# A change to a kernel

A Trainium2 kernel in raw Bass for eight cores. Each change is traced through the code before it is run; then its result is given, and at the end why.

## The inputs

The reference program's inputs, by name, type and shape, before any split over the cores:

~~~text
L0_attn_x: float32 [8, 2048, 1024]
L0_attn_fwd_a_logit: float32 [1024]
L0_attn_fwd_Wx: float32 [1024, 1024]
L0_attn_fwd_bx: float32 [1024]
L0_attn_fwd_Wgx: float32 [1024, 1024]
L0_attn_fwd_bgx: float32 [1024]
L0_attn_fwd_Wga: float32 [1024, 1024]
L0_attn_fwd_bga: float32 [1024]
L0_attn_fwd_Wo: float32 [1024, 1024]
L0_attn_fwd_bo: float32 [1024]
L0_attn_bwd_a_logit: float32 [1024]
L0_attn_bwd_Wx: float32 [1024, 1024]
L0_attn_bwd_bx: float32 [1024]
L0_attn_bwd_Wgx: float32 [1024, 1024]
L0_attn_bwd_bgx: float32 [1024]
L0_attn_bwd_Wga: float32 [1024, 1024]
L0_attn_bwd_bga: float32 [1024]
L0_attn_bwd_Wo: float32 [1024, 1024]
L0_attn_bwd_bo: float32 [1024]
L0_attn_ld_W: float32 [1024, 1024]
L0_attn_ld_b: float32 [1024]
L0_ffn_weights: float32 [1024, 1024]
L0_ffn_scale: float32 [1024]
L0_ffn_bias: float32 [1024]
~~~

## The kernel

This version passes the check below.

~~~python
import numpy as np
import concourse.bass as bass
import concourse.mybir as mybir
from concourse.bass_utils import run_bass_kernel_spmd
F32 = mybir.dt.float32
BF16 = mybir.dt.bfloat16
AF = mybir.ActivationFunctionType
ALU = mybir.AluOpType
D = 1024
S = 2048
B = 8
CH = 8
NT = 4
EPS = 1e-5
VEC_NAMES = ["af", "ab", "bxf", "bxb", "bgxf", "bgxb", "bgaf", "bgab",
             "bof", "bob"]
VCOL = {n: i * 8 for i, n in enumerate(VEC_NAMES)}
W_NAMES = ["Wxf", "Wxb", "Wgxf", "Wgxb", "Wgaf", "Wgab", "Wof", "Wob", "Wld", "Wffn"]
PLAN = []
for q in range(4):
    PLAN += [("L", 4 * q), ("L", 4 * q + 1), ("L", 4 * q + 2)]
    if q < 3:
        PLAN += [("T", 4 * q, 0), ("L", 4 * q + 3)]
        for g in range(4):
            PLAN += [("W", q + 1, 2 * g), ("T", 4 * q + g, 1), ("W", q + 1, 2 * g + 1), ("F", 4 * q + g)]
            PLAN += [("T", 4 * q + g + 1, 0)] * (g < 3)
LAST = list(range(12, 16))
PLAN += [("T", 12, None), ("L", 15), ("T", 13, None), ("F", 12), ("T", 14, None), ("F", 13), ("T", 15, None),
         ("F", 14), ("F", 15)]
PLAN_ACT = list(PLAN)
for i in range(1, len(PLAN)):
    if PLAN[i][0] == "T" and PLAN[i][1] < 12 and PLAN[i - 1][0] != "L":
        PLAN_ACT[i - 1], PLAN_ACT[i] = PLAN[i], PLAN[i - 1]
def build_program():
    nc = bass.Bass("TRN2", target_bir_lowering=False)
    x_hbm = nc.dram_tensor("x", [128, 4 * 4096], F32, kind="ExternalInput")
    xt_hbm = nc.dram_tensor("xt", [S, D], F32, kind="ExternalInput")
    rows_hbm = nc.dram_tensor("rows", [3, D], F32, kind="ExternalInput")
    w_hbm = {}
    for wn in W_NAMES:
        w_hbm[wn] = nc.dram_tensor(wn, [128, CH * D], F32, kind="ExternalInput")
    vecs_hbm = nc.dram_tensor("vecs", [128, 8 * len(VEC_NAMES)], F32, kind="ExternalInput")
    out_hbm = nc.dram_tensor("out", [S, D], F32, kind="ExternalOutput")
    A1 = nc.alloc_sbuf_tensor("A1", [128, 16384], BF16)
    A2 = nc.alloc_sbuf_tensor("A2", [128, 16384], BF16)
    A3 = nc.alloc_sbuf_tensor("A3", [128, 16384], BF16)
    A4 = nc.alloc_sbuf_tensor("A4", [128, 16384], BF16)
    A5 = nc.alloc_sbuf_tensor("A5", [128, 16384], BF16)
    SL = nc.alloc_sbuf_tensor("SL", [128, 4096], BF16)
    WO = nc.alloc_sbuf_tensor("WO", [128, 16384], BF16)
    ldb_sb = nc.alloc_sbuf_tensor("ldb_sb", [128, 1024], F32)
    unit_sb = nc.alloc_sbuf_tensor("unit_sb", [128, 128], BF16)
    wt_sb = nc.alloc_sbuf_tensor("wt_sb", [128, 512], F32)
    stat_sb = nc.alloc_sbuf_tensor("stat_sb", [128, 2 * 16 * 5], F32)
    vecs_sb = nc.alloc_sbuf_tensor("vecs_sb", [128, 8 * len(VEC_NAMES)], F32)
    dvec_sb = nc.alloc_sbuf_tensor("dvec_sb", [128, 48], F32)
    ps = nc.alloc_psum_tensor("ps", [128, 4096], F32)
    def f32v(arena, byte_off, n):
        return arena.ap()[:, byte_off // 2: byte_off // 2 + 2 * n].bitcast(F32)
    def vcol(nm, o):
        return vecs_sb[:, VCOL[nm] + o: VCOL[nm] + o + 1]
    def bank(b, n=1):
        return ps.ap()[:, b * 512:(b + n) * 512]
    def wtile(base_ap, o, k):
        return base_ap[:, o * 1024 + k * 128: o * 1024 + (k + 1) * 128]
    def slab(wn, o):
        return w_hbm[wn].ap()[:, o * 1024:(o + 1) * 1024]
    def pair(ap2):
        return ap2.rearrange("p (c t) -> p c t", c=2)
    eps_ap = dvec_sb[:, 40:41]
    xp_ap = [f32v(A5, 4096 * i, 1024) for i in range(8)]
    xg3 = A1.ap().rearrange("p (k t) -> p k t", k=CH)
    gx_ap = [f32v(A4, 0, 2048), f32v(A5, 0, 2048)]
    ga_ap = [f32v(A4, 8192, 2048), f32v(A5, 8192, 2048)]
    ab_ap = [f32v(A4, 16384, 2048), f32v(A5, 16384, 2048)]
    slab_ap = [SL.ap()[:, i * 1024:(i + 1) * 1024] for i in range(4)]
    wof, wob = WO.ap()[:, 0:8192], WO.ap()[:, 8192:16384]
    wld = A3.ap()[:, 0:8192]
    def rowslab(base, k):
        return base[:, k * 1024:(k + 1) * 1024]
    def wsg(k):
        return (A4 if k < 4 else A5).ap()[:, 12288 + (k % 4) * 1024: 12288 + (k % 4 + 1) * 1024]
    def xf(i):
        return f32v(SL, (i % 2) * 4096, 1024) if i in (2, 3) else f32v(A4, (i % 2) * 4096, 1024)
    def g2(k):
        return A5.ap()[:, k * 512:(k + 1) * 512]
    def xr(t):
        return f32v(A4, 8192 + (t % 4) * 4096, 1024)
    def x1(t):
        base = A5.ap()[:, 4096:8192] if t < 12 else A2.ap()[:, 0:4096]
        return base[:, (t % 4) * 1024:(t % 4 + 1) * 1024]
    def x1t(q):
        base = A5.ap()[:, 8192:12288] if q < 3 else A2.ap()[:, 4096:8192]
        return base.rearrange("p (k t) -> p k t", k=CH)
    def ff(t):
        if t >= 12:
            return f32v(A1, (t - 12) * 4096, 1024)
        return f32v(SL, (t % 4) * 4096, 1024) if t % 4 < 2 else f32v(A3, 8192 + (t % 4) * 4096, 1024)
    fsc_row, fbi_row = f32v(A3, 24576, 1024), f32v(A3, 28672, 1024)
    def stat(norm, t, j):
        c = (norm * 16 + t) * 5 + j
        return stat_sb[:, c:c + 1]
    def tokens(hbm, t):
        return hbm.ap()[t * 128:(t + 1) * 128, :]
    TILES = [it for it in PLAN if it[0] in ("L", "F")]
    def tile_pair(it):
        return bank(4 + 2 * (TILES.index(it) % 2), 2)
    def turn_bank(t, h):
        return bank(3) if t < 12 else bank(2 * (t % 2), 2)
    def wbank(q, o):
        return bank(o if q == 0 else (8 * q + o) % 3)
    sem = nc.alloc_semaphore
    d_vecs = sem("d_vecs")
    d_xp = [sem(f"d_xp{i}") for i in range(8)]
    d_xp0b = sem("d_xp0b")
    d_wx = [sem(f"d_wx{i}") for i in range(16)]
    d_slab = [sem(f"d_slab{i}") for i in range(4)]
    d_wo = [sem(f"d_wo{i}") for i in range(16)]
    d_wld = [sem(f"d_wld{i}") for i in range(8)]
    d_wt = sem("d_wt")
    d_xf = [sem(f"d_xf{i}") for i in range(4)]
    d_xr = [sem(f"d_xr{i}") for i in range(4)]
    d_rows = [sem(f"d_rows{i}") for i in range(3)]
    d_out = [sem(f"d_out{i}") for i in range(4)]
    d_last = [sem(f"d_last{i}") for i in range(len(LAST))]
    s_const = sem("s_const")
    s_ae = sem("s_ae")
    s_dvec = sem("s_dvec")
    s_warm = sem("s_warm")
    s_gelu = sem("s_gelu")
    s_p2 = sem("s_p2")
    s_xb = sem("s_xb")
    s_gx = sem("s_gx")
    s_ga = sem("s_ga")
    s_sig = sem("s_sig")
    s_a = sem("s_a")
    s_asq = sem("s_asq")
    s_t = sem("s_t")
    s_gxx = sem("s_gxx")
    s_xin = sem("s_xin")
    s_scan = sem("s_scan")
    s_sgn = sem("s_sgn")
    s_rows = sem("s_rows")
    s_wo = sem("s_wo")
    s_u = sem("s_u")
    s_g2 = sem("s_g2")
    s_xx = sem("s_xx")
    s_ld = sem("s_ld")
    s_r1 = sem("s_r1")
    s_sq1 = sem("s_sq1")
    s_m1 = sem("s_m1")
    s_var1 = sem("s_var1")
    s_ln1 = sem("s_ln1")
    s_rstd1 = sem("s_rstd1")
    s_x1 = sem("s_x1")
    s_unit = sem("s_unit")
    s_turn = sem("s_turn")
    s_x1t = sem("s_x1t")
    s_turn_end = sem("s_turn_end")
    s_x1t_end = sem("s_x1t_end")
    s_ff = sem("s_ff")
    s_fs = sem("s_fs")
    s_fb = sem("s_fb")
    s_rl = sem("s_rl")
    s_r2 = sem("s_r2")
    s_sq2 = sem("s_sq2")
    s_m2 = sem("s_m2")
    s_var2 = sem("s_var2")
    s_ln2 = sem("s_ln2")
    s_rstd2 = sem("s_rstd2")
    s_nm2 = sem("s_nm2")
    s_o = sem("s_o")
    s_mean_end = sem("s_mean_end")
    s_nm14 = sem("s_nm14")
    s_o14 = sem("s_o14")
    s_o_dve = sem("s_o_dve")
    def store(e, t):
        e.wait_ge(s_o, t + 1)
        e.dma_start(tokens(out_hbm, t), ff(t)).then_inc(d_out[t % 4], 16)
    def load_xf(e, i):
        if i in (2, 3):
            e.wait_ge(s_gx, 16)
            e.wait_ge(s_ga, 16)
        if i >= 4:
            e.wait_ge(s_u, 2 * i - 6 if i < 6 else 2 * i - 2)
        e.dma_start(xf(i), x_hbm.ap()[:, i * 1024:(i + 1) * 1024]).then_inc(d_xf[i if i < 4 else i % 2], 16)
    def load_xr(e, t):
        e.dma_start(xr(t), tokens(xt_hbm, t)).then_inc(d_xr[t % 4], 16)
    def sync_program(e):
        x0 = x_hbm.ap()[:, 0:1024]
        e.dma_start(xp_ap[0][:, 0:512], x0[:, 0:512]).then_inc(d_xp[0], 16)
        e.dma_start(xp_ap[0][:, 512:1024], x0[:, 512:1024]).then_inc(d_xp0b, 16)
        for j in range(1, 16):
            if j == 4:
                e.wait_ge(d_wx[5], 16)
            if j >= 8:
                e.wait_ge(s_gelu, j - 6)
            e.dma_start(xp_ap[j % 8], x_hbm.ap()[:, j * 1024:(j + 1) * 1024]).then_inc(d_xp[j % 8], 16)
        e.dma_start(ldb_sb[:], row(0)).then_inc(d_rows[0], 16)
        for n in range(16):
            if n > 0:
                e.wait_ge(s_sgn, n)
            e.dma_start(wt_sb[:], w_hbm["Wffn"].ap()[:, n * 512:(n + 1) * 512]).then_inc(d_wt, 16)
        e.wait_ge(s_scan, 15)
        for i in range(4):
            load_xf(e, i)
        load_xr(e, 0)
        e.wait_ge(d_wld[4], 16)
        for t in range(1, 4):
            load_xr(e, t)
        load_xf(e, 4)
        load_xf(e, 5)
        e.wait_ge(s_gxx, 16)
        e.dma_start(fsc_row, row(1)).then_inc(d_rows[1], 16)
        e.dma_start(fbi_row, row(2)).then_inc(d_rows[2], 16)
        for t in range(16):
            e.wait_ge(s_x1, t + 1)
            if t < 12:
                load_xr(e, t + 4)
            if t % 4 == 3:
                for i in range(t + 3, min(t + 7, 16)):
                    load_xf(e, i)
        for t, s_applied, n in ((12, s_o_dve, 1), (13, s_o_dve, 2), (15, s_o_dve, 3), (14, s_o14, 1)):
            e.wait_ge(s_applied, n)
            e.dma_start(tokens(out_hbm, t), ff(t)).then_inc(d_last[t - LAST[0]], 16)
        for i in range(len(LAST)):
            e.wait_ge(d_last[i], 16)
    def row(j):
        return bass.AP(rows_hbm, j * D, [[0, 128], [1, D]])
    def gpsimd_program(e):
        e.memset(unit_sb[:], 1.0).then_inc(s_unit, 1)
        e.wait_ge(s_unit, 1)
        e.affine_select(out=unit_sb[:], in_=unit_sb[:], pattern=[[1, 128]], compare_op=ALU.is_equal, fill=0.0,
                        base=0, channel_multiplier=-1).then_inc(s_unit, 1)
        for k in range(CH):
            e.dma_start(A4.ap()[:, k * 1024:(k + 1) * 1024], slab("Wxf", k)).then_inc(d_wx[k], 16)
        e.wait_ge(d_xp[5], 32)
        for oc in range(CH):
            e.dma_start(A4.ap()[:, 8192 + oc * 1024: 8192 + (oc + 1) * 1024], slab("Wxb", oc)
                        ).then_inc(d_wx[8 + oc], 16)
        for n in range(16):
            o = n % CH
            names = ("Wgxf", "Wgaf") if n < 8 else ("Wgxb", "Wgab")
            if n >= 2:
                e.wait_ge(s_gx, n - 1)
            e.dma_start(slab_ap[n % 2], slab(names[0], o)).then_inc(d_slab[n % 2], 16)
            if n >= 2:
                e.wait_ge(s_ga, n - 1)
            e.dma_start(slab_ap[2 + n % 2], slab(names[1], o)).then_inc(d_slab[2 + n % 2], 16)
            e.dma_start(WO.ap()[:, n * 1024:(n + 1) * 1024], slab("Wof" if n < 8 else "Wob", o)
                        ).then_inc(d_wo[n], 16)
        e.wait_ge(s_ga, 16)
        e.wait_ge(s_gxx, 12)
        for k in range(CH):
            e.dma_start(rowslab(wld, k), slab("Wld", k)).then_inc(d_wld[k], 16)
        for t in range(LAST[0]):
            store(e, t)
        for i in range(4):
            e.wait_ge(d_out[i], 48)
    def tensor_program(e):
        def fwd(q, o, k):
            return e.matmul(bank(o), A4.ap()[:, k * 1024 + o * 128: k * 1024 + (o + 1) * 128],
                            A1.ap()[:, k * 2048 + q * 512: k * 2048 + (q + 1) * 512],
                            start=k == 0, stop=k == CH - 1)
        for k in range(6):
            e.wait_ge(s_gelu, [1, 2, 3, 3, 4, 4][k])
            e.wait_ge(d_wx[k], 16)
            for o in range(CH):
                fwd(0, o, k)
        e.wait_ge(s_gelu, 5)
        for o in range(CH):
            for k in range(6, CH):
                if o == 0:
                    e.wait_ge(d_wx[k], 16)
                mm = fwd(0, o, k)
            mm.then_inc(s_p2, 1)
        for k in range(6):
            if k % 2 == 0:
                e.wait_ge(s_gelu, 6 + k // 2)
            for o in range(4):
                if k == 0:
                    e.wait_ge(s_xb, o + 1)
                fwd(1, o, k)
        e.wait_ge(s_gelu, 9)
        for o in range(4):
            for k in range(6, CH):
                mm = fwd(1, o, k)
            mm.then_inc(s_p2, 1)
        for q in range(1, 4):
            for o in range(4 if q == 1 else 0, CH):
                e.wait_ge(s_xb, 8 * (q - 1) + o + 1)
                for k in range(CH):
                    if o == 0 and k % 2 == 0:
                        e.wait_ge(s_gelu, 4 * q + k // 2 + 2)
                    mm = fwd(q, o, k)
                mm.then_inc(s_p2, 1)
        for o in range(CH):
            e.wait_ge(d_wx[8 + o], 16)
            for q in range(4):
                u = 32 + 4 * o + q
                e.wait_ge(s_xb, u - 7)
                for k in range(CH):
                    mm = e.matmul(bank(u % 8), wtile(A4.ap()[:, 8192:16384], o, k),
                                  A1.ap()[:, k * 2048 + q * 512: k * 2048 + (q + 1) * 512],
                                  start=k == 0, stop=k == CH - 1)
                mm.then_inc(s_p2, 1)
        for n in range(16):
            xb = A2 if n < CH else A3
            for g in range(2):
                if n == 0:
                    e.wait_ge(s_xb, 60 + 4 * g)
                else:
                    e.wait_ge(s_sig, 2 * (n - 1) + g + 1)
                e.wait_ge(d_slab[2 * g + n % 2], 16 * (n // 2 + 1))
                for k in range(CH):
                    for t in range(NT):
                        mm = e.matmul(bank(4 * g + t), slab_ap[2 * g + n % 2][:, k * 128:(k + 1) * 128],
                                      xb.ap()[:, k * 2048 + t * 512: k * 2048 + (t + 1) * 512],
                                      start=k == 0, stop=k == CH - 1)
                mm.then_inc(s_ga if g else s_gx, 1)
        def hcol(arena, q, k):
            return arena.ap()[:, k * 2048 + q * 512: k * 2048 + (q + 1) * 512]
        e.wait_ge(s_scan, 8)
        for o in range(CH):
            e.wait_ge(s_sig, 31 + o // 4)
            e.wait_ge(d_wo[o], 16)
            for k in range(CH):
                e.matmul(bank(o), wtile(wof, o, k), hcol(A1, 0, k), start=k == 0, stop=False)
        for o in range(CH):
            e.wait_ge(d_wo[8 + o], 16)
            for k in range(CH):
                if o == 0:
                    e.wait_ge(s_scan, 8 + k + 1)
                mm = e.matmul(bank(o), wtile(wob, o, k), hcol(A2, 0, k), start=False, stop=k == CH - 1)
            mm.then_inc(s_wo, 1)
        def pair_free(it):
            i = TILES.index(it)
            if i < 2:
                e.wait_ge(s_g2, 6 + 2 * i)
            else:
                before = TILES[i - 2]
                e.wait_ge(s_r1 if before[0] == "L" else s_fs, before[1] + 1)
        def tile_matmuls(it, lhs, rhs, k):
            for h in range(2):
                mm = e.matmul(tile_pair(it)[:, h * 512:(h + 1) * 512], lhs, rhs[:, h * 512:(h + 1) * 512],
                              start=k == 0, stop=k == CH - 1)
            return mm
        for it in PLAN:
            if it[0] == "W":
                q, o = it[1], it[2]
                e.wait_ge(s_g2, 8 * q + o - 2 if (q, o) >= (1, 3) else 3)
                for k in range(CH):
                    e.matmul(wbank(q, o), wtile(wof, o, k), hcol(A1, q, k), start=k == 0, stop=False)
                for k in range(CH):
                    mm = e.matmul(wbank(q, o), wtile(wob, o, k), hcol(A2, q, k), start=False, stop=k == CH - 1)
                mm.then_inc(s_wo, 1)
            elif it[0] == "L":
                t = it[1]
                q, c = t // 4, (t % 4) * 128
                pair_free(it)
                for k in range(CH):
                    if c == 0:
                        e.wait_ge(s_g2, 8 * q + k + 1)
                    if t == 0:
                        e.wait_ge(d_wld[k], 16)
                    mm = tile_matmuls(it, g2(k)[:, c:c + 128], rowslab(wld, k), k)
                mm.then_inc(s_ld, 1)
            elif it[0] == "T":
                t, h = it[1], it[2]
                n = 2 * t + (h or 0)
                if it == ("T", 0, 0):
                    e.wait_ge(s_unit, 2)
                    e.wait_ge(s_g2, 4)
                if h == 0 or t >= 12:
                    e.wait_ge(s_x1, t + 1)
                if 0 < n < 24:
                    e.wait_ge(s_x1t, n)
                if t in (12, 13):
                    e.wait_ge(s_g2, 32)
                    e.wait_ge(s_x1t, 24)
                if t >= 14:
                    e.wait_ge(s_x1t_end, t - 13)
                for k in range(CH) if h is None else range(4 * h, 4 * h + 4):
                    c = k if h is None else k - 4 * h
                    mm = e.matmul(turn_bank(t, h)[:, c * 128:(c + 1) * 128], x1(t)[:, k * 128:(k + 1) * 128],
                                  unit_sb[:], start=True, stop=True)
                mm.then_inc(s_turn if t < 12 else s_turn_end, 1)
            else:
                t = it[1]
                q, c = t // 4, (t % 4) * 128
                pair_free(it)
                if t < 12:
                    e.wait_ge(s_x1t, 2 * t + 2)
                else:
                    e.wait_ge(s_x1t_end, t - 11)
                if t == 0:
                    e.wait_ge(s_sgn, 16)
                for k in range(CH):
                    mm = tile_matmuls(it, x1t(q)[:, k, c:c + 128], wsg(k), k)
                mm.then_inc(s_ff, 1)
    def scalar_program(e):
        e.dma_start(vecs_sb[:], vecs_hbm.ap()).then_inc(d_vecs, 16)
        e.wait_ge(s_const, 3)
        e.activation(dvec_sb[:, 43:44], dvec_sb[:, 42:43], AF.Gelu_apprx_tanh).then_inc(s_warm, 1)
        e.wait_ge(d_xp[0], 16)
        e.activation(xg3[:, 0, 0:512], xp_ap[0][:, 0:512], AF.Gelu_apprx_tanh).then_inc(s_gelu, 1)
        e.wait_ge(d_xp0b, 16)
        e.activation(xg3[:, 1, 0:512], xp_ap[0][:, 512:1024], AF.Gelu_apprx_tanh).then_inc(s_gelu, 1)
        for j in range(1, 16):
            q, c = j // 4, 2 * (j % 4)
            e.wait_ge(d_xp[j % 8], 16 * (j // 8 + 1))
            e.activation(xg3[:, c:c + 2, q * 512:(q + 1) * 512], pair(xp_ap[j % 8]), AF.Gelu_apprx_tanh
                         ).then_inc(s_gelu, 1)
        e.wait_ge(d_vecs, 16)
        e.activation(dvec_sb[:, 0:8], vecs_sb[:, VCOL["af"]:VCOL["af"] + 8], AF.Sigmoid).then_inc(s_ae, 1)
        e.activation(dvec_sb[:, 8:16], vecs_sb[:, VCOL["ab"]:VCOL["ab"] + 8], AF.Sigmoid).then_inc(s_ae, 1)
        for n in range(16):
            o, p = n % CH, n % 2
            e.wait_ge(s_gx, n + 1)
            if n >= 2:
                e.wait_ge(s_scan, n - 1)
            e.activation(gx_ap[p], bank(0, 4), AF.Sigmoid, bias=vcol("bgxf" if n < CH else "bgxb", o)
                         ).then_inc(s_sig, 1)
            e.wait_ge(s_ga, n + 1)
            e.activation(ga_ap[p], bank(4, 4), AF.Sigmoid, bias=vcol("bgaf" if n < CH else "bgab", o)
                         ).then_inc(s_sig, 1)
            e.wait_ge(s_a, n + 1)
            e.activation(ga_ap[p], ab_ap[p], AF.Square).then_inc(s_asq, 1)
            e.wait_ge(s_asq, n + 1)
            e.activation(ga_ap[p], ga_ap[p], AF.Sqrt, bias=1.0, scale=-1.0).then_inc(s_t, 1)
        def gelu_u(q, o):
            if q > 0 and o == 0:
                e.wait_ge(s_ld, 4 * q)
            e.wait_ge(s_u, 8 * q + o + 1)
            e.activation(g2(o), wbank(q, o), AF.Gelu_apprx_tanh, bias=dvec_sb[:, 16 + o:17 + o]
                         ).then_inc(s_g2, 1)
        def turned(t, h):
            e.wait_ge(s_turn, 2 * t + h + 1)
            if h == 0 and t >= 4:
                e.wait_ge(s_ff, t - 3)
            e.activation(x1t(t // 4)[:, 4 * h:4 * h + 4, (t % 4) * 128:(t % 4 + 1) * 128],
                         turn_bank(t, h).rearrange("p (k t) -> p k t", k=4), AF.Identity).then_inc(s_x1t, 1)
        def turned_end(t):
            e.wait_ge(s_turn_end, t - 11)
            e.activation(x1t(3)[:, :, (t % 4) * 128:(t % 4 + 1) * 128],
                         turn_bank(t, None).rearrange("p (k t) -> p k t", k=CH), AF.Identity).then_inc(s_x1t_end, 1)
        def square1(t):
            e.wait_ge(s_r1, t + 1)
            if 4 <= t < 12:
                e.wait_ge(s_sq2, t - 3)
            if t >= 12:
                e.wait_ge(s_wo, 32)
            e.activation(x1(t), xr(t), AF.Square, scale=1.0 / 32, accum_out=stat(0, t, 1)).then_inc(s_sq1, 1)
        def rstd1(t):
            e.wait_ge(s_var1, t + 1)
            e.activation(stat(0, t, 4), stat(0, t, 3), AF.Ln, bias=eps_ap, scale=-1.0).then_inc(s_ln1, 1)
            e.wait_ge(s_ln1, t + 1)
            e.activation(stat(0, t, 4), stat(0, t, 4), AF.Exp, scale=-0.5).then_inc(s_rstd1, 1)
        def relu(t):
            e.wait_ge(s_fb, t + 1)
            e.activation(ff(t), ff(t), AF.Relu).then_inc(s_rl, 1)
        def square2(t):
            e.wait_ge(s_r2, t + 1)
            e.activation(x1(t), ff(t), AF.Square, bias=dvec_sb[:, 41:42], scale=1.0 / 32,
                         accum_out=stat(1, t, 1)).then_inc(s_sq2, 1)
        def rstd2(t):
            e.wait_ge(s_var2, t + 1)
            e.activation(stat(1, t, 4), stat(1, t, 3), AF.Ln, bias=eps_ap, scale=-1.0).then_inc(s_ln2, 1)
            e.wait_ge(s_ln2, t + 1)
            e.activation(stat(1, t, 4), stat(1, t, 4), AF.Exp, scale=-0.5).then_inc(s_rstd2, 1)
        def apply2(t):
            if t == 14:
                e.wait_ge(s_nm14, 1)
            else:
                e.wait_ge(s_nm2, t + 1)
            e.activation(ff(t), ff(t), AF.Identity, bias=stat(1, t, 2), scale=stat(1, t, 4)
                         ).then_inc(s_o14 if t == 14 else s_o, 1)
        for o in range(CH):
            gelu_u(0, o)
        owed = None
        for it in PLAN_ACT:
            t = it[1]
            if it[0] == "W":
                q, o = it[1], it[2]
                gelu_u(q, o)
                if owed is not None:
                    square2(owed)
                    owed = None
                if o == 7:
                    for i in range(4 * q - 4, 4 * q - 1):
                        rstd2(i)
            elif it[0] == "T":
                if t < 12:
                    turned(t, it[2])
            elif it[0] == "L":
                if t == 15:
                    turned_end(13)
                square1(t)
                if owed is not None:
                    square2(owed)
                    owed = None
                if t == 14:
                    turned_end(12)
                if t >= 4 and t % 4 < 2 and t != 13:
                    apply2(t - 3)
                rstd1(t)
                if t >= 4 and t % 4 == 2:
                    rstd2(t - 3)
                if t in (7, 11):
                    apply2(t - 4)
            elif t not in LAST:
                if t % 4 == 3:
                    apply2(t - 3)
                relu(t)
                owed = t
        apply2(10)
        turned_end(14)
        relu(12)
        apply2(11)
        turned_end(15)
        relu(13)
        square2(12)
        relu(14)
        square2(13)
        rstd2(12)
        relu(15)
        rstd2(13)
        square2(14)
        square2(15)
        rstd2(14)
        rstd2(15)
        apply2(14)
    def vector_program(e):
        e.memset(eps_ap, EPS).then_inc(s_const, 1)
        e.memset(dvec_sb[:, 41:42], -100.0 / 32).then_inc(s_const, 1)
        e.memset(dvec_sb[:, 42:43], 0.0).then_inc(s_const, 1)
        e.wait_ge(d_vecs, 16)
        e.tensor_add(dvec_sb[:, 16:24], vecs_sb[:, VCOL["bof"]:VCOL["bof"] + 8],
                     vecs_sb[:, VCOL["bob"]:VCOL["bob"] + 8]).then_inc(s_dvec, 1)
        e.wait_ge(s_dvec, 1)
        e.tensor_scalar_mul(dvec_sb[:, 16:24], dvec_sb[:, 16:24], 0.5).then_inc(s_dvec, 1)
        e.wait_ge(s_dvec, 2)
        e.wait_ge(s_const, 3)
        for u in range(64):
            if u < 32:
                xb, q, o, bias = A2, u // 8, u % 8, "bxf"
            else:
                xb, q, o, bias = A3, u % 4, (u - 32) // 4, "bxb"
            e.wait_ge(s_p2, u + 1)
            e.tensor_scalar_add(xb.ap()[:, o * 2048 + q * 512: o * 2048 + (q + 1) * 512], bank(u % 8),
                                vcol(bias, o)).then_inc(s_xb, 1)
        e.wait_ge(s_xb, 64)
        e.wait_ge(s_ae, 2)
        for n in range(16):
            d, o, p = n // CH, n % CH, n % 2
            e.wait_ge(s_sig, 2 * n + 2)
            if n >= 2:
                e.wait_ge(s_scan, n - 1)
            e.tensor_single_scalar(ab_ap[p], ga_ap[p], dvec_sb[:, 8 * d + o: 8 * d + o + 1], ALU.mult
                                   ).then_inc(s_a, 1)
            e.tensor_mul(gx_ap[p], gx_ap[p], (A2 if d == 0 else A3).ap()[:, o * 2048:(o + 1) * 2048]
                         ).then_inc(s_gxx, 1)
            e.wait_ge(d_wt, 16 * (n + 1))
            e.tensor_scalar(wsg(n // 2)[:, (n % 2) * 512:(n % 2 + 1) * 512], wt_sb[:], 0.0, 0.5,
                            ALU.is_ge, ALU.subtract).then_inc(s_sgn, 1)
            e.wait_ge(s_gxx, n + 1)
            e.wait_ge(s_t, n + 1)
            e.tensor_mul(gx_ap[p], gx_ap[p], ga_ap[p]).then_inc(s_xin, 1)
            e.wait_ge(s_xin, n + 1)
            hv = (A1 if d == 0 else A2).ap()[:, o * 2048:(o + 1) * 2048]
            if d == 0:
                e.tensor_tensor_scan(hv, ab_ap[p], gx_ap[p], 0.0, ALU.mult, ALU.add).then_inc(s_scan, 1)
            else:
                e.tensor_tensor_scan(hv[:, ::-1], ab_ap[p][:, ::-1], gx_ap[p][:, ::-1], 0.0,
                                     ALU.mult, ALU.add).then_inc(s_scan, 1)
        def mix(q, o):
            i = 4 * q + o // 2
            e.wait_ge(s_wo, 8 * q + o + 1)
            e.wait_ge(d_xf[i if i < 4 else i % 2], 16 if i < 4 else 16 * (i // 2))
            b = wbank(q, o)
            e.scalar_tensor_tensor(b, b, 0.5, xf(i)[:, (o % 2) * 512:(o % 2 + 1) * 512], ALU.mult, ALU.add
                                   ).then_inc(s_u, 1)
        def residual(t):
            e.wait_ge(d_xr[t % 4], 16 * (t // 4 + 1))
            e.scalar_tensor_tensor(xr(t), xr(t), 2.0, ldb_sb[:], ALU.mult, ALU.add).then_inc(s_xx, 1)
        def res1(t):
            e.wait_ge(s_xx, t + 1)
            e.wait_ge(s_ld, t + 1)
            e.scalar_tensor_tensor(xr(t), tile_pair(("L", t)), 1.0, xr(t), ALU.mult, ALU.add,
                                   accum_out=stat(0, t, 0)).then_inc(s_r1, 1)
        def mean1(t):
            e.wait_ge(s_r1, t + 1)
            e.tensor_scalar_mul(stat(0, t, 2), stat(0, t, 0), 1.0 / D).then_inc(s_m1, 1)
        def var1(t):
            e.wait_ge(s_sq1, t + 1)
            e.wait_ge(s_m1, t + 1)
            e.scalar_tensor_tensor(stat(0, t, 3), stat(0, t, 2), stat(0, t, 2), stat(0, t, 1),
                                   ALU.mult, ALU.subtract).then_inc(s_var1, 1)
        def apply1(t):
            e.wait_ge(s_rstd1, t + 1)
            e.tensor_scalar(x1(t), xr(t), stat(0, t, 2), stat(0, t, 4), ALU.subtract, ALU.mult).then_inc(s_x1, 1)
        def scaled(t):
            e.wait_ge(s_ff, t + 1)
            if 4 <= t < 12:
                e.wait_ge(d_out[t % 4], 16 * (t // 4))
            e.tensor_tensor(ff(t), tile_pair(("F", t)), fsc_row, ALU.mult).then_inc(s_fs, 1)
        def biased(t):
            e.wait_ge(s_fs, t + 1)
            e.tensor_tensor(ff(t), ff(t), fbi_row, ALU.add).then_inc(s_fb, 1)
        def res2(t):
            e.wait_ge(s_rl, t + 1)
            e.scalar_tensor_tensor(ff(t), ff(t), 200.0, x1(t), ALU.min, ALU.add, accum_out=stat(1, t, 0)
                                   ).then_inc(s_r2, 1)
        def mean2(t):
            e.wait_ge(s_r2, t + 1)
            e.tensor_scalar(stat(1, t, 2), stat(1, t, 0), 1.0 / D, -100.0, ALU.mult, ALU.add).then_inc(s_m2, 1)
            if t in (12, 13, 15):
                e.wait_ge(s_m2, t + 1)
                e.tensor_scalar_mul(stat(1, t, 0), stat(1, t, 0), 1.0 / D).then_inc(s_mean_end, 1)
        def var2(t):
            e.wait_ge(s_sq2, t + 1)
            e.wait_ge(s_m2, t + 1)
            e.scalar_tensor_tensor(stat(1, t, 3), stat(1, t, 2), stat(1, t, 2), stat(1, t, 1),
                                   ALU.mult, ALU.subtract).then_inc(s_var2, 1)
        def nmean2(t):
            e.wait_ge(s_rstd2, t + 1)
            e.scalar_tensor_tensor(stat(1, t, 2), stat(1, t, 0), -1.0 / D, stat(1, t, 4), ALU.mult, ALU.mult
                                   ).then_inc(s_nm2, 1)
        def rows_ready():
            e.wait_ge(d_rows[1], 16)
            e.tensor_scalar_mul(fsc_row, fsc_row, 2.0).then_inc(s_rows, 1)
            e.wait_ge(d_rows[2], 16)
            e.tensor_scalar_add(fbi_row, fbi_row, 100.0).then_inc(s_rows, 1)
            e.wait_ge(s_rows, 2)
        for o in range(CH):
            mix(0, o)
        e.wait_ge(d_rows[0], 16)
        residual(0)
        owed = None
        for it in PLAN:
            t = it[1]
            if it[0] == "W":
                q, o = it[1], it[2]
                mix(q, o)
                if owed is not None:
                    res2(owed)
                    mean2(owed)
                    owed = None
                if o % 2 == 1:
                    residual(4 * q + o // 2)
                if o == 7:
                    for i in range(4 * q - 4, 4 * q - 1):
                        var2(i)
            elif it[0] == "L":
                res1(t)
                if t % 4 > 0:
                    apply1(t - 1)
                if owed is not None:
                    res2(owed)
                    mean2(owed)
                    owed = None
                if t >= 4 and t % 4 == 1:
                    var2(t - 2)
                mean1(t)
                if t < 3:
                    residual(t + 1)
                var1(t)
                if t % 4 == 3:
                    if t >= 4:
                        nmean2(t - 4)
                    apply1(t)
                if t == 3:
                    rows_ready()
            elif it[0] == "F" and t not in LAST:
                scaled(t)
                if t % 4 == 3:
                    for i in range(t - 3, t):
                        nmean2(i)
                biased(t)
                owed = t
        def apply2(t, n):
            e.wait_ge(s_rstd2, t + 1)
            e.wait_ge(s_mean_end, n)
            e.tensor_scalar(ff(t), ff(t), stat(1, t, 0), stat(1, t, 4), ALU.subtract, ALU.mult).then_inc(s_o_dve, 1)
        scaled(12)
        biased(12)
        scaled(13)
        biased(13)
        res2(12)
        mean2(12)
        scaled(14)
        biased(14)
        var2(12)
        res2(13)
        mean2(13)
        scaled(15)
        biased(15)
        var2(13)
        res2(14)
        mean2(14)
        res2(15)
        mean2(15)
        apply2(12, 1)
        var2(14)
        apply2(13, 2)
        var2(15)
        e.wait_ge(s_rstd2, 15)
        e.scalar_tensor_tensor(stat(1, 14, 2), stat(1, 14, 0), -1.0 / D, stat(1, 14, 4), ALU.mult, ALU.mult
                               ).then_inc(s_nm14, 1)
        apply2(15, 3)
    with nc.Block() as block:
        @block.tensor
        def _(e):
            tensor_program(e)
        @block.vector
        def _(e):
            vector_program(e)
        @block.scalar
        def _(e):
            scalar_program(e)
        @block.sync
        def _(e):
            sync_program(e)
        @block.gpsimd
        def _(e):
            gpsimd_program(e)
    nc.finalize()
    return nc
_NC_CACHE = {}
def _blocked(w):
    return np.ascontiguousarray(
        w.reshape(8, 128, 8, 128).transpose(1, 2, 0, 3).reshape(128, 8192))
def _by_rows(w):
    return np.ascontiguousarray(w.reshape(8, 128, 1024).transpose(1, 0, 2).reshape(128, 8192))
def kernel(L0_attn_x, L0_attn_fwd_a_logit, L0_attn_fwd_Wx, L0_attn_fwd_bx,
           L0_attn_fwd_Wgx, L0_attn_fwd_bgx, L0_attn_fwd_Wga, L0_attn_fwd_bga,
           L0_attn_fwd_Wo, L0_attn_fwd_bo, L0_attn_bwd_a_logit, L0_attn_bwd_Wx,
           L0_attn_bwd_bx, L0_attn_bwd_Wgx, L0_attn_bwd_bgx, L0_attn_bwd_Wga,
           L0_attn_bwd_bga, L0_attn_bwd_Wo, L0_attn_bwd_bo, L0_attn_ld_W,
           L0_attn_ld_b, L0_ffn_weights, L0_ffn_scale, L0_ffn_bias):
    x = np.asarray(L0_attn_x, dtype=np.float32)
    assert x.shape == (B, S, D)
    if "nc" not in _NC_CACHE:
        _NC_CACHE["nc"] = build_program()
    nc = _NC_CACHE["nc"]
    wmap = {
        "Wxf": _by_rows(np.asarray(L0_attn_fwd_Wx, np.float32)),
        "Wxb": _blocked(np.asarray(L0_attn_bwd_Wx, np.float32)),
        "Wgxf": _blocked(np.asarray(L0_attn_fwd_Wgx, np.float32)),
        "Wgxb": _blocked(np.asarray(L0_attn_bwd_Wgx, np.float32)),
        "Wgaf": _blocked(np.asarray(L0_attn_fwd_Wga, np.float32)),
        "Wgab": _blocked(np.asarray(L0_attn_bwd_Wga, np.float32)),
        "Wof": _blocked(np.asarray(L0_attn_fwd_Wo, np.float32)),
        "Wob": _blocked(np.asarray(L0_attn_bwd_Wo, np.float32)),
        "Wld": _by_rows(np.asarray(L0_attn_ld_W, np.float32)),
        "Wffn": _by_rows(np.ascontiguousarray(np.asarray(L0_ffn_weights, np.float32).T)),
    }
    vecs = np.zeros((128, 8 * len(VEC_NAMES)), np.float32)
    rows = np.stack([np.asarray(v, np.float32) for v in (L0_attn_ld_b, L0_ffn_scale, L0_ffn_bias)])
    vv = {
        "af": L0_attn_fwd_a_logit, "ab": L0_attn_bwd_a_logit,
        "bxf": L0_attn_fwd_bx, "bxb": L0_attn_bwd_bx,
        "bgxf": L0_attn_fwd_bgx, "bgxb": L0_attn_bwd_bgx,
        "bgaf": L0_attn_fwd_bga, "bgab": L0_attn_bwd_bga,
        "bof": L0_attn_fwd_bo, "bob": L0_attn_bwd_bo,
    }
    for nm, v in vv.items():
        vecs[:, VCOL[nm]:VCOL[nm] + 8] = np.asarray(v, np.float32).reshape(8, 128).T
    in_maps = []
    for b in range(B):
        m = {"x": np.ascontiguousarray(x[b].reshape(4, 512, 8, 128).transpose(3, 0, 2, 1).reshape(128, 16384)),
             "xt": x[b], "rows": rows, "vecs": vecs}
        m.update(wmap)
        in_maps.append(m)
    res = run_bass_kernel_spmd(nc, in_maps, core_ids=list(range(B)))
    out = np.empty((B, S, D), np.float32)
    for b in range(B):
        out[b] = np.asarray(res.results[b]["out"]).reshape(S, D)
    return out
~~~

## The check

Each version is built for the chip and then run in the instruction-level simulator with its race detector on. The run must end, and the outputs must be finite and agree with the reference within bounds. A version can fail by a data race, a semaphore race, a deadlock, NaN or inf, wrong values, a read of memory that it has not written, or a refusal by the build. The simulator fills memory that was never written with NaN and refuses most reads of bytes that still belong to an earlier tile.

## Change 1, to the kernel above

~~~diff
--- before.py
+++ after.py
@@ -31,6 +31,7 @@
 for i in range(1, len(PLAN)):
     if PLAN[i][0] == "T" and PLAN[i][1] < 12 and PLAN[i - 1][0] != "L":
         PLAN_ACT[i - 1], PLAN_ACT[i] = PLAN[i], PLAN[i - 1]
+XORD = [(0, 0), (1, 0), (0, 1), (0, 2), (0, 3), (1, 1), (1, 2), (1, 3)] + [(q, c) for q in (2, 3) for c in range(4)]
 def build_program():
     nc = bass.Bass("TRN2", target_bir_lowering=False)
     x_hbm = nc.dram_tensor("x", [128, 4 * 4096], F32, kind="ExternalInput")
@@ -76,6 +77,10 @@
     slab_ap = [SL.ap()[:, i * 1024:(i + 1) * 1024] for i in range(4)]
     wof, wob = WO.ap()[:, 0:8192], WO.ap()[:, 8192:16384]
     wld = A3.ap()[:, 0:8192]
+    def part(q, o):
+        return f32v(WO, (8 * q + o) * 2048, 512)
+    def wst(k):
+        return f32v(A3, k * 4096, 1024)
     def rowslab(base, k):
         return base[:, k * 1024:(k + 1) * 1024]
     def wsg(k):
@@ -128,6 +133,10 @@
     s_dvec = sem("s_dvec")
     s_warm = sem("s_warm")
     s_gelu = sem("s_gelu")
+    s_wx = sem("s_wx")
+    s_part = sem("s_part")
+    s_part_dve = sem("s_part_dve")
+    s_part_act = sem("s_part_act")
     s_p2 = sem("s_p2")
     s_xb = sem("s_xb")
     s_gx = sem("s_gx")
@@ -187,15 +196,26 @@
     def load_xr(e, t):
         e.dma_start(xr(t), tokens(xt_hbm, t)).then_inc(d_xr[t % 4], 16)
     def sync_program(e):
+        def load_x(j):
+            q, c = XORD[j]
+            n = 4 * q + c
+            e.dma_start(xp_ap[j % 8], x_hbm.ap()[:, n * 1024:(n + 1) * 1024]).then_inc(d_xp[j % 8], 16)
+        def load_wx(k):
+            e.dma_start(wst(k), slab("Wxf", k)).then_inc(d_wx[k], 16)
         x0 = x_hbm.ap()[:, 0:1024]
         e.dma_start(xp_ap[0][:, 0:512], x0[:, 0:512]).then_inc(d_xp[0], 16)
+        load_wx(0)
         e.dma_start(xp_ap[0][:, 512:1024], x0[:, 512:1024]).then_inc(d_xp0b, 16)
-        for j in range(1, 16):
-            if j == 4:
-                e.wait_ge(d_wx[5], 16)
+        load_wx(1)
+        load_x(1)
+        for j in range(2, 5):
+            load_wx(2 * j - 2)
+            load_x(j)
+            load_wx(2 * j - 1)
+        for j in range(5, 16):
             if j >= 8:
                 e.wait_ge(s_gelu, j - 6)
-            e.dma_start(xp_ap[j % 8], x_hbm.ap()[:, j * 1024:(j + 1) * 1024]).then_inc(d_xp[j % 8], 16)
+            load_x(j)
         e.dma_start(ldb_sb[:], row(0)).then_inc(d_rows[0], 16)
         for n in range(16):
             if n > 0:
@@ -232,8 +252,6 @@
         e.wait_ge(s_unit, 1)
         e.affine_select(out=unit_sb[:], in_=unit_sb[:], pattern=[[1, 128]], compare_op=ALU.is_equal, fill=0.0,
                         base=0, channel_multiplier=-1).then_inc(s_unit, 1)
-        for k in range(CH):
-            e.dma_start(A4.ap()[:, k * 1024:(k + 1) * 1024], slab("Wxf", k)).then_inc(d_wx[k], 16)
         e.wait_ge(d_xp[5], 32)
         for oc in range(CH):
             e.dma_start(A4.ap()[:, 8192 + oc * 1024: 8192 + (oc + 1) * 1024], slab("Wxb", oc)
@@ -247,6 +265,8 @@
             if n >= 2:
                 e.wait_ge(s_ga, n - 1)
             e.dma_start(slab_ap[2 + n % 2], slab(names[1], o)).then_inc(d_slab[2 + n % 2], 16)
+            if n == 0:
+                e.wait_ge(s_xb, 16)
             e.dma_start(WO.ap()[:, n * 1024:(n + 1) * 1024], slab("Wof" if n < 8 else "Wob", o)
                         ).then_inc(d_wo[n], 16)
         e.wait_ge(s_ga, 16)
@@ -261,33 +281,50 @@
         def fwd(q, o, k):
             return e.matmul(bank(o), A4.ap()[:, k * 1024 + o * 128: k * 1024 + (o + 1) * 128],
                             A1.ap()[:, k * 2048 + q * 512: k * 2048 + (q + 1) * 512],
-                            start=k == 0, stop=k == CH - 1)
-        for k in range(6):
-            e.wait_ge(s_gelu, [1, 2, 3, 3, 4, 4][k])
-            e.wait_ge(d_wx[k], 16)
+                            start=k == 0 or (k == 2 and q < 2), stop=k == CH - 1 or (k == 1 and q < 2))
+        def part_out(n, o):
+            e.wait_ge(s_part_act if o % 2 else s_part_dve, 4 * n + o // 2 + 1)
+        for k in range(2):
+            e.wait_ge(s_gelu, k + 1)
+            e.wait_ge(s_wx, k + 1)
             for o in range(CH):
+                mm = fwd(0, o, k)
+                if k == 1:
+                    mm.then_inc(s_part, 1)
+        e.wait_ge(s_gelu, 3)
+        for o in range(CH):
+            part_out(0, o)
+            fwd(1, o, 0)
+            fwd(1, o, 1).then_inc(s_part, 1)
+        for k in range(2, 6):
+            e.wait_ge(s_gelu, 3 + k // 2)
+            e.wait_ge(s_wx, k + 1)
+            for o in range(CH):
+                if k == 2:
+                    part_out(1, o)
                 fwd(0, o, k)
-        e.wait_ge(s_gelu, 5)
+        e.wait_ge(s_gelu, 6)
         for o in range(CH):
             for k in range(6, CH):
                 if o == 0:
-                    e.wait_ge(d_wx[k], 16)
+                    e.wait_ge(s_wx, k + 1)
                 mm = fwd(0, o, k)
             mm.then_inc(s_p2, 1)
-        for k in range(6):
-            if k % 2 == 0:
-                e.wait_ge(s_gelu, 6 + k // 2)
+        for k in range(2, 6):
+            e.wait_ge(s_gelu, 6 + k // 2)
             for o in range(4):
-                if k == 0:
+                if k == 2:
                     e.wait_ge(s_xb, o + 1)
                 fwd(1, o, k)
         e.wait_ge(s_gelu, 9)
-        for o in range(4):
-            for k in range(6, CH):
+        for o in range(CH):
+            if o >= 4:
+                e.wait_ge(s_xb, o + 1)
+            for k in range(6 if o < 4 else 2, CH):
                 mm = fwd(1, o, k)
             mm.then_inc(s_p2, 1)
-        for q in range(1, 4):
-            for o in range(4 if q == 1 else 0, CH):
+        for q in range(2, 4):
+            for o in range(CH):
                 e.wait_ge(s_xb, 8 * (q - 1) + o + 1)
                 for k in range(CH):
                     if o == 0 and k % 2 == 0:
@@ -407,7 +444,11 @@
         e.wait_ge(d_xp0b, 16)
         e.activation(xg3[:, 1, 0:512], xp_ap[0][:, 512:1024], AF.Gelu_apprx_tanh).then_inc(s_gelu, 1)
         for j in range(1, 16):
-            q, c = j // 4, 2 * (j % 4)
+            if j in (2, 3):
+                for o in range(1, CH, 2):
+                    e.wait_ge(s_part, 8 * (j - 2) + o + 1)
+                    e.activation(part(j - 2, o), bank(o), AF.Identity).then_inc(s_part_act, 1)
+            q, c = XORD[j][0], 2 * XORD[j][1]
             e.wait_ge(d_xp[j % 8], 16 * (j // 8 + 1))
             e.activation(xg3[:, c:c + 2, q * 512:(q + 1) * 512], pair(xp_ap[j % 8]), AF.Gelu_apprx_tanh
                          ).then_inc(s_gelu, 1)
@@ -534,6 +575,23 @@
         e.memset(eps_ap, EPS).then_inc(s_const, 1)
         e.memset(dvec_sb[:, 41:42], -100.0 / 32).then_inc(s_const, 1)
         e.memset(dvec_sb[:, 42:43], 0.0).then_inc(s_const, 1)
+        def cast(k):
+            e.wait_ge(d_wx[k], 16)
+            e.tensor_copy(A4.ap()[:, k * 1024:(k + 1) * 1024], wst(k)).then_inc(s_wx, 1)
+        def part_away(q, o):
+            e.wait_ge(s_part, 8 * q + o + 1)
+            e.tensor_copy(part(q, o), bank(o)).then_inc(s_part_dve, 1)
+        for k in range(3):
+            cast(k)
+        for o in range(0, CH, 2):
+            part_away(0, o)
+        part_away(1, 0)
+        part_away(1, 2)
+        cast(3)
+        part_away(1, 4)
+        part_away(1, 6)
+        for k in range(4, CH):
+            cast(k)
         e.wait_ge(d_vecs, 16)
         e.tensor_add(dvec_sb[:, 16:24], vecs_sb[:, VCOL["bof"]:VCOL["bof"] + 8],
                      vecs_sb[:, VCOL["bob"]:VCOL["bob"] + 8]).then_inc(s_dvec, 1)
@@ -541,14 +599,20 @@
         e.tensor_scalar_mul(dvec_sb[:, 16:24], dvec_sb[:, 16:24], 0.5).then_inc(s_dvec, 1)
         e.wait_ge(s_dvec, 2)
         e.wait_ge(s_const, 3)
+        e.wait_ge(s_wx, CH)
+        e.wait_ge(s_part_dve, 8)
+        e.wait_ge(s_part_act, 8)
         for u in range(64):
             if u < 32:
                 xb, q, o, bias = A2, u // 8, u % 8, "bxf"
             else:
                 xb, q, o, bias = A3, u % 4, (u - 32) // 4, "bxb"
             e.wait_ge(s_p2, u + 1)
-            e.tensor_scalar_add(xb.ap()[:, o * 2048 + q * 512: o * 2048 + (q + 1) * 512], bank(u % 8),
-                                vcol(bias, o)).then_inc(s_xb, 1)
+            xq = xb.ap()[:, o * 2048 + q * 512: o * 2048 + (q + 1) * 512]
+            if u < 16:
+                e.scalar_tensor_tensor(xq, bank(u % 8), vcol(bias, o), part(q, o), ALU.add, ALU.add).then_inc(s_xb, 1)
+            else:
+                e.tensor_scalar_add(xq, bank(u % 8), vcol(bias, o)).then_inc(s_xb, 1)
         e.wait_ge(s_xb, 64)
         e.wait_ge(s_ae, 2)
         for n in range(16):
~~~

### Trace

1. Hunks in order.
- `XORD`: a 16-entry list giving the order of x blocks.
- `part(q, o)`: fp32 views over WO. `wst(k)`: fp32 views over A3.
- Four semaphores: `s_wx`, `s_part`, `s_part_dve`, `s_part_act`.
- Sync: x blocks follow `XORD`. Wxf now arrives as fp32 in A3 on the sync queue. The `d_wx[5]` wait is gone.
- GpSimd: its Wxf loads are removed. `wait_ge(s_xb, 16)` is added before the first WO load.
- Tensor: q=0 and q=1 are split into k=0..1 and k=2..7, with new start/stop flags and waits on `s_part_*` and `s_wx`.
- Scalar: odd banks are copied to `part` before j=2 and j=3, and the gelu destination follows `XORD`.
- Vector: eight casts from A3 to A4, even-bank copies, three waits, and a fused add for u<16.

2. Sizes of the views. `part` ends at 15·2048+2048 = 32768 bytes, exactly WO (16384 bf16). `wst` ends at 7·4096+4096 = 32768, exactly A3. No tensor is added. The semaphores stay below the 256 on the core, of which some are reserved: about 74 DMA ones and under 65 others.

3. Is every x block loaded once, and in the right slot? `XORD` holds (0,0..3), (1,0..3), (2,0..3) and (3,0..3), 16 entries. `n = 4 * q + c` matches the host layout: 4096 columns per q, 512 per k, so block c holds k=2c and 2c+1. ACT writes `xg3[:, c:c + 2, ...]` with c doubled. The sync loops issue j=1, then 2..4, then 5..15. Weights: `load_wx(0)`, `load_wx(1)`, then 2j-2 and 2j-1 for j=2,3,4, giving 2..7. All eight are present.

4. Slot reuse. j=8 overwrites slot 0 after `s_gelu` ≥ 2, which is after both halves of j=0. j=15 waits for 9, and the gelu of j=7 makes the count 9. `d_xp[j % 8]` still climbs 16 then 32, with the second DMA issued only after the first was consumed. There is never more than one DMA in flight per semaphore, as the Trainium skill's DMA page asks.

5. Which gelu count means which data? Count 1 is q0 k0; 2 is q0 k1; 3 is q1 k0-1; 4, 5, 6 are q0 k2-3, k4-5, k6-7; 7, 8, 9 are q1 k2-3, k4-5, k6-7; 10 starts q2. Tensor waits 1 and 2 for q0 k0 and k1, 3 for q1 k0-1, `3 + k // 2` = 4 and 5 for q0 k2..5, and 6 for k6-7. Then `6 + k // 2` = 7 and 8 serve q1, then 9. For q=2 the formula `4 * q + k // 2 + 2` gives 10..13, and q=3 gives 14..17. All agree.

6. Weights. `cast(k)` waits `d_wx[k]` at 16, reads fp32 A3 and writes bf16 A4, both SBUF on VectorE. Its order is 0,1,2, then 3, then 4..7, so `s_wx` ≥ k+1 names cast k. Tensor waits `s_wx` k+1 for k=0,1, then k=2..5, then 6 and 7 at o=0. The q=1 matmuls at k=0,1 come after the wait for 2 on the same queue. Wxb goes to A4 columns from 8192, disjoint from the casts.

7. Do the split accumulations start cleanly? `start=k == 0 or (k == 2 and q < 2)` and `stop=k == CH - 1 or (k == 1 and q < 2)`. Bank o sees q0 {0,1}, q1 {0,1}, q0 {2..7}, q1 {2..7}, each group opened by a start. The groups on one bank never overlap. For q=2,3 the flags reduce to 0 and 7. The lost k=0,1 sums must come back from `part`.

8. Evacuation of bank o. `s_part` rises in o order: 1..8 in the q0 k=1 loop, 9..16 for q1. Vector waits `8 * q + o + 1` for even o and ACT the same for odd o with q=j-2. Before overwriting, tensor calls `part_out(n, o)`: `4 * n + o // 2 + 1`. For n=0, o=0 that is dve 1; o=5 is act 3; for n=1, o=6 dve 8; o=7 act 8. Vector issues evens 0,2,4,6 for q0 and then q1; ACT issues 1,3,5,7. Counts name the right copy. At k=2 `part_out(1, o)` precedes `fwd(0, o, 2)`.

9. Could a copy meet another engine in its PSUM bank? ACT holds odd banks, DVE even ones, and PE returns only after the copy's increment. The PSUM page counts collisions per bank and quadrant; none is left open.

10. Is there a cycle? ACT before gelu j=2 needs `s_part` 8, hence gelus 1 and 2 and casts 0 and 1. PE for `s_part` 9..16 needs gelu 3 (j=1, before the copies) and the q0 copies. Vector reaches those after cast(2), which needs only a DMA issued without a wait. ACT before j=3 needs `s_part` up to 16, which needs only copies of q0 by ACT (already issued) and DVE. DVE places `cast(3)` between q1 copies; it depends only on DMA. PE k=2 needs gelu 4, which ACT issues before its j=3 copies. No ring.

11. Later q0/q1 reuse. For o<4 at k=2 PE waits `s_xb` o+1, and for o≥4 it waits `s_xb` o+1 inside the last loop before k=2. `s_p2` goes 1..8 for q0, then 9..16 in o order 0..7, matching u. q=2 waits `s_xb` 9..16 for bank o. Good.

12. The fused add. `scalar_tensor_tensor(xq, bank(u % 8), vcol(bias, o), part(q, o), ALU.add, ALU.add)` has one PSUM tensor, an SBUF scalar and an SBUF tensor, so the one-PSUM-input limit holds. `d_vecs` was waited for earlier. `s_part_dve` ≥ 8 and `s_part_act` ≥ 8 precede the loop, covering the same-engine copies too. For u<16 q is 0 or 1, as `part` expects. The value is k0-1 plus k2-7 plus bias.

13. WO reuse. GpSimd's first WO DMA waits `s_xb` 16, so all 16 readers of `part` have finished, and through them the writers. Loads n≥1 follow that wait on the issuing queue. Does the stall block something `s_xb` 16 needs? Those sums use Wxf and x from sync only; Wxb and the n=0 slabs are already issued. No deadlock.

14. A3 reuse. xb for the backward pass is written to A3 from u=32 by DVE, after `wait_ge(s_wx, CH)`, so the casts have read it. A5 slots and A4 gates are written later, behind the unchanged chains through `s_xb` and `s_gx`. The removed `d_wx[5]` wait protected no bytes: slots 4..7 were fresh.

15. No fault was found. The riskiest access is the Wo DMA over `part` in WO, closed by `e.wait_ge(s_xb, 16)`; next is the bank overwrite, closed by `part_out`. The forecast is a pass.

Verdict before the run: it passes the check (chance of passing: 91 in 100).

### Result

The version passed the check. It also gave the right result on a Trainium2 chip.

## Why change 1 passed

A near version failed with a data race:

~~~text
RaceCondition: Single-core race (core 0)
WRITE(WO) without proper synchronization with prior op READ(WO) which is DVE instruction #22, but this WRITE is only synchronized with DVE instructions through #10. The current op is SDMA packets on SWDGE queue 0 (qPoolDynamic) engines 0,1,2,3,4,5,6,7,8,9,10,11,12,13,14,15 (#10 on engine 0).
[cut]
~~~

From that version to this one:

~~~diff
--- before.py
+++ after.py
@@ -266,4 +266,6 @@
                 e.wait_ge(s_ga, n - 1)
             e.dma_start(slab_ap[2 + n % 2], slab(names[1], o)).then_inc(d_slab[2 + n % 2], 16)
+            if n == 0:
+                e.wait_ge(s_xb, 16)
             e.dma_start(WO.ap()[:, n * 1024:(n + 1) * 1024], slab("Wof" if n < 8 else "Wob", o)
                         ).then_inc(d_wo[n], 16)
~~~

The easiest break is the second life of WO. `part(q, o)` places the sixteen fp32 k=0,1 sums of q=0 and q=1 over all 32768 bytes of WO, and the fused adds for `u < 16` read them back. GpSimd then loads Wo into the same bytes.

Apart from the wait for its own `s_unit`, its only earlier gate is `e.wait_ge(d_xp[5], 32)`. The j=13 load issues after `s_gelu` 7. That implies `s_part` 16, hence the even q=0 copies, but no fused add. `e.wait_ge(s_xb, 16)` supplies the missing order: VectorE raises `s_xb` once per add, so 16 means that every read of `part` has finished.

The near version lacks only that line, and its message names the pair's engines: a write to WO by a `qPoolDynamic` DMA, ordered with VectorE only through #10, against a VectorE read #22. Counting compute instructions from one, #10 is `part_away(0, 6)` and #22 is the first fused add, reading `part(0, 0)`. The write is likely the n=0 Wo load, whose 2048 bytes are that same part.

The rule comes from the code and the message: a DMA into borrowed bytes must be ordered after every earlier read of them, here by the wait for `s_xb` 16. Before this change nothing else lived in WO at that time.

The trace in hindsight. Step 13 decided it: it named the first WO DMA, the `s_xb` 16 that it waits for, and why that stall blocks nothing that the sums need. Steps 5, 8 and 11 carry the gelu, `s_part` and `s_xb` counts, and all agree with the code on a recount. 

Step 14 passes over the later A4 and A5 reuse as "unchanged chains" without tracing the waits one by one; the pass, in the simulator and on a chip, is consistent with it. The near version's message shows that step 13's line is needed, since nothing else orders the read of `part(0, 0)` before the n=0 Wo load.

To carry over. When a change borrows a buffer for partial results before its usual DMA load, find the last read of the borrowed bytes and check that the issuing queue waits for that read's increment, and that nothing the read needs sits behind that wait.
